# A change to a kernel

A Trainium2 kernel in raw Bass. Each change is traced through the code before it is run; then its result is given, and at the end why.

## The inputs

The reference program's inputs, by name, type and shape:

~~~text
x: float32 [8, 512, 512]
ctx_1024: float32 [8, 77, 512]
cond_1024: float32 [8, 512]
mask_BxS2_bf1: bool [8, 77]
mask_SxS_bk0: bool [512, 512]
L0_xcond_Wq: float32 [512, 512]
L0_xcond_bq: float32 [512]
L0_xcond_Wkv: float32 [512, 1024]
L0_xcond_bkv: float32 [1024]
L0_xcond_Wp: float32 [512, 512]
L0_xcond_bp: float32 [512]
L0_xcond_Wss_q: float32 [512, 1024]
L0_xcond_bss_q: float32 [1024]
L0_xcond_Wss_kv: float32 [512, 1024]
L0_xcond_bss_kv: float32 [1024]
L1_xcond_adaLN_W: float32 [512, 4608]
L1_xcond_adaLN_b: float32 [4608]
L1_xcond_norm1_w: float32 [512]
L1_xcond_qkv_W: float32 [512, 1536]
L1_xcond_attn_out_W: float32 [512, 512]
L1_xcond_normc_w: float32 [512]
L1_xcond_cq_W: float32 [512, 512]
L1_xcond_ck_W: float32 [512, 512]
L1_xcond_cv_W: float32 [512, 512]
L1_xcond_co_W: float32 [512, 512]
L1_xcond_norm2_w: float32 [512]
L1_xcond_mlp_W1: float32 [512, 2048]
L1_xcond_mlp_b1: float32 [2048]
L1_xcond_mlp_W2: float32 [2048, 512]
L1_xcond_mlp_b2: float32 [512]
~~~

## The kernel

This version passes the check below. Parts that the changes do not touch are left out, as marked.

~~~python
from contextlib import ExitStack
import numpy as np
import concourse.bass as bass
from concourse import mybir
F32 = mybir.dt.float32
F32R = mybir.dt.float32r
BF16 = mybir.dt.bfloat16
U8 = mybir.dt.uint8
ALU = mybir.AluOpType
ACT = mybir.ActivationFunctionType
AX_X = mybir.AxisListType.X
P = 128
B = 8
S = 512
D = 512
# ... lines 16 to 18 left out
KC = D // P
TT = S // P
HG = P // HD
NG = NH // HG
GL = HG * L
FF = 4 * D
NF = FF // P
# ... lines 26 to 28 left out
BIG16 = 3.3895313892515355e38
LAG = 3
PR = 8
STEPS = NG * TT
# ... lines 33 to 37 left out
NORM_TURN = 8
class Count:
    def __init__(self, nc, ctx, name, per, unit=1, base=None):
        self.sem = ctx.enter_context(nc.semaphore(name))
        self.per, self.unit, self.base = per, unit, per if base is None else base
# ... lines 43 to 64 left out
def prologue(nc, k):
    with ExitStack() as ctx:
        def sb(name, shape, dt=F32):
            return ctx.enter_context(nc.sbuf_tensor("p_" + name, shape, dt))
        def ps(name):
            return ctx.enter_context(nc.psum_tensor("p_ps_" + name, [P, 512], F32))
        used = []
        def sem(name):
            used.append(ctx.enter_context(nc.semaphore("p_" + name)))
# ... lines 74 to 110 left out
        for w, bias, n, src in (("L0_xcond_Wss_q", "L0_xcond_bss_q", 2, 0), ("L0_xcond_Wss_kv", "L0_xcond_bss_kv", 2, 0),
                                ("L1_xcond_adaLN_W", "L1_xcond_adaLN_b", 9, 1)):
# ... lines 113 to 353 left out
    def __init__(self, nc, ctx, tag):
        def count(name, per, unit=1):
            return Count(nc, ctx, f"{tag}_{name}", per, unit)
        self.x_in = count("x_in", 1, 16)
        self.stats_done = count("stats_done", TT)
        self.mean_var = count("mean_var", TT)
        self.var_eps_done = count("var_eps_done", 1)
        self.rstd_done = count("rstd_done", 1)
        self.normed = count("normed", TT)
        self.mod_done = count("mod_done", 1)
        self.high = count("high", KC)
        self.low = count("low", KC)
def norm_stats(dve, nm, bf, n, tiles=range(TT)):
# ... lines 367 to 372 left out
def norm_rstd(pool, nm, bf, n, neg_half):
    wait_apart(pool, nm.mean_var.sem, nm.mean_var.at(n, TT))
    pool.tensor_scalar(bf["var_eps"][:, :], bf["mv"][:, :, 1], EPS, None, ALU.add).then_inc(nm.var_eps_done.sem, 1)
    pool.wait_ge(nm.var_eps_done.sem, nm.var_eps_done.at(n, 1))
    pool.tensor_tensor(bf["rstd"][:, :], bf["var_eps"][:, :], neg_half[:, :], ALU.pow).then_inc(nm.rstd_done.sem, 1)
def norm_apply(dve, nm, bf, n, tiles=range(TT)):
    dve.wait_ge(nm.rstd_done.sem, nm.rstd_done.at(n, 1))
    for t in tiles:
        dve.tensor_scalar(bf["x"][:, t, :], bf["x"][:, t, :], bf["mv"][:, t, 0:1], bf["rstd"][:, t:t + 1],
                          ALU.subtract, ALU.mult).then_inc(nm.normed.sem, 1)
# ... lines 383 to 385 left out
def mod_copy(dve, nm, bf, mod, b, n, used, used_at):
    dve.wait_ge(used.sem, used_at)
    dve.tensor_copy(bf["mod"][:, :, :, :], mod[:, :, :, bass.ds(b, 1)]).then_inc(nm.mod_done.sem, 1)
def split(dve, nm, n, c, full, high, low):
    dve.tensor_copy(high, full).then_inc(nm.high.sem, 1)
# ... lines 391 to 418 stand in the diff
    def __init__(self, nc, ctx):
        def count(name, per, unit=1):
            return Count(nc, ctx, f"x_{name}", per, unit)
        self.norm = Norm(nc, ctx, "x")
        self.keys_in = count("keys_in", HG, 16)
        self.vals_in = count("vals_in", 1, 16)
        self.gate_in = count("gate_in", 1, 16)
        self.res_in = count("res_in", 1, 16)
        self.dense_mm = count("dense_mm", 8)
        self.dense_out = count("dense_out", 8)
        self.scored = count("scored", 16)
        self.masked = count("masked", 16)
        self.row_max = count("row_max", 16)
        self.shifted = count("shifted", 16)
        self.exped = count("exped", 16)
        self.summed = count("summed", 16)
        self.inverted = count("inverted", 16)
        self.probs = count("probs", 16)
        self.turned = count("turned", 16)
        self.turned_out = count("turned_out", 16)
        self.attended = count("attended", NG)
        self.att_high = count("att_high", NG)
        self.att_low = count("att_low", NG)
        self.projected = count("projected", TT)
        self.gated = count("gated", TT)
        self.added = count("added", TT)
        self.stored = Count(nc, ctx, "x_stored", 1, 16, base=0)
def cross_phase(nc, k, c, layer, src, dst):
    with ExitStack() as ctx:
        def sb(name, shape, dt=F32):
            return ctx.enter_context(nc.sbuf_tensor(f"x{layer}_" + name, shape, dt))
        def ps(name):
            return ctx.enter_context(nc.psum_tensor(f"x{layer}_ps_" + name, [P, 512], F32))
        off = layer * B
        nm = c.norm
        if layer == 0:
            wq, wo, mod, gate_op = "L0_xcond_Wq", "L0_xcond_Wp", k.mod[0], ALU.add
        else:
            wq, wo, mod, gate_op = "L1_xcond_cq_W", "L1_xcond_co_W", k.mod[2], ALU.mult
        bf = norm_buffers(sb)
        wqh, wql = sb("wqh", [P, KC, D], F32R), sb("wql", [P, KC, D], F32R)
        woh, wol = sb("woh", [P, KC, D], F32R), sb("wol", [P, KC, D], F32R)
# ... lines 461 to 467 left out
        probs = sb("probs", [P, STEPS, GL])
# ... lines 469 to 472 left out
        res = sb("res", [P, TT, D])
        bq = sb("bq", [P, KC])
        mask = sb("mask", [P, L])
        if layer == 1:
# ... lines 477 to 492 stand in the diff
                    if before and u % 2 == 0 and 2 <= u <= 2 * TT:
                        project_out(b - 1, u // 2 - 1)
                    if after and n % 2 == 0 and 2 <= n <= 2 * NG:
                        query_out(b + 1, n // 2 - 1, 1 - par)
                    if rest == 1 and g >= 0:
                        attend_out(b, g, par)
                    elif rest == 1 and before:
                        attend_out(b - 1, g + NG, 1 - par)
                    score(b, n, par)
                    if n >= TURN_LAG:
                        turn(b, n - TURN_LAG)
                    elif before:
                        turn(b - 1, n - TURN_LAG + STEPS)
                    if after and n < 2 * NG:
                        query(b + 1, n // 2, n % 2)
                    if rest == 0 and g >= 0:
                        attend(b, g, par)
                    elif rest == 0 and before:
                        attend(b - 1, g + NG, 1 - par)
                    if after2:
                        norm(b + 2, n)
# ... lines 514 to 520 stand in the diff
                query_out(0, m, 0)
            for n in range(STEPS):
                norm(1, n)
# ... lines 524 to 540 left out
        def nothing(*_):
            pass
        @block.sync
        def _(sp):
# ... lines 545 to 548 left out
            def load_x(b):
                wait_apart(sp, c.dense_out.sem, c.dense_out.at(b + off, KC - 8))
                sp.dma_start(bf["x"][:, :, :], row(src, b)).then_inc(nm.x_in.sem, 16)
# ... lines 552 to 558 left out
            def load_vals(b):
                wait_apart(sp, c.attended.sem, c.attended.at(b + off, 0))
                sp.dma_start(vals[:, :], k.vals[layer][bass.ds(b * L, L), :]).then_inc(c.vals_in.sem, 16)
            def load_res(b, first=False):
                if layer == 1:
                    wait_apart(sp, c.gated.sem, c.gated.at(b + off, 0))
                    sp.dma_start(gate[:, :], k.gates[1][bass.ds(b, 1), :].rearrange("o n -> (o n)").partition_broadcast(P)).then_inc(c.gate_in.sem, 16)
                if not (layer == 0 and first):
# ... lines 567 to 573 stand in the diff
            else:
                sp.dma_start(mask_u8[:, :], k.ins["mask_BxS2_bf1"].rearrange("b s -> (b s)").partition_broadcast(P)).then_inc(mask_in, 16)
            sp.wait_ge(keys_zeroed, 2)
            load_keys(0, 0)
            load_vals(0)
# ... lines 579 to 585 stand in the diff
                for i in range(2):
# ... lines 587 to 597 left out
        def _(pool):
# ... lines 599 to 603 left out
            def norm(b, n):
# ... lines 605 to 609 left out
            def score(b, n, par):
# ... lines 611 to 614 left out
            def project_out(b, t):
# ... lines 616 to 618 left out
                pool.tensor_tensor(res[:, t, :], res[:, t, :], gated[:, t % 2, :], ALU.add).then_inc(c.added.sem, 1)
# ... lines 620 to 633 stand in the diff
                n, ch = b + off, step - NORM_TURN - 1
                if 0 <= ch < KC:
# ... lines 636 to 638 left out
                    act.wait_ge(nm.low.sem, nm.low.at(n, ch + 1 - KC))
                    act.activation(full[:, ch, :], dense[ch % 2][:, :], ACT.Identity, bias=bf["mod"][:, 1, ch, :],
                                   scale=bf["mod"][:, 0, ch, :]).then_inc(c.dense_out.sem, 1)
                    act.wait_ge(c.dense_out.sem, c.dense_out.at(n, ch + 1))
                    act.copy(xh[:, ch, :], full[:, ch, :]).then_inc(nm.high.sem, 1)
            def query_out(b, m, par):
# ... lines 645 to 649 left out
            def score(b, n, par):
# ... lines 651 to 654 left out
                act.activation(probs[:, n, :], scores[:, n % 4, :], ACT.Exp, scale=SCALE).then_inc(c.exped.sem, 1)
            def turn(b, h):
# ... lines 657 to 660 left out
                act.copy(probs_t[h // HG % 2][:, h % HG, :], turn_ps[h % 2][0:L, :]).then_inc(c.turned_out.sem, 1)
# ... lines 662 to 668 stand in the diff
                for q in (nm.stats_done, nm.mean_var, nm.normed, nm.mod_done, nm.low, c.row_max, c.shifted, c.summed,
                          c.inverted, c.att_low, c.gated):
# ... lines 671 to 677 stand in the diff
                dve.wait_ge(mask_done, 1)
            def norm(b, step):
                n, ch = b + off, step - NORM_TURN - 2
# ... lines 681 to 718 left out
            def attend_out(b, g, par):
                dve.wait_ge(c.att_high.sem, c.att_high.at(b + off, g + 1))
                dve.tensor_tensor(al[par][:, g, :], att_ps[:, :], ah[par][:, g, :].bitcast(F32), ALU.subtract).then_inc(c.att_low.sem, 1)
            def project_out(b, t):
                n0 = b + off
                if t == 0:
                    dve.wait_ge(c.gate_in.sem, c.gate_in.at(0, 1) if layer == 0 else c.gate_in.at(b + 1, 1))
# ... lines 726 to 738 stand in the diff
                    if ch == 0:
                        pe.wait_ge(nm.normed.sem, nm.normed.at(n, TT))
                    pe.wait_ge(c.dense_out.sem, c.dense_out.at(n, ch - 1))
# ... lines 742 to 744 left out
            def query(b, m, half):
# ... lines 746 to 754 left out
            def score(b, n, par):
# ... lines 756 to 764 left out
            def turn(b, h):
# ... lines 766 to 772 left out
            def attend(b, g, par):
# ... lines 774 to 782 left out
                last.then_inc(c.attended.sem, 1)
# ... lines 784 to 789 stand in the diff
                last = split_matmul(pe, out_ps[:, :], [(ah[par][:, ch, t * P:(t + 1) * P], al[par][:, ch, t * P:(t + 1) * P]) for ch in range(KC)],
# ... lines 791 to 797 stand in the diff
                                            ("value", 2), ("value", 3)] + [("qk", n) for n in range(4, 8)]
DENSE_NOW = {0: [("value", 2, 0)], 1: [("value", 2, 1)], 2: [("value", 3, 0), ("value", 3, 1)],
# ... lines 800 to 805 left out
STATS_AT, APPLY_AT, TURN_AT = (4, 6), (9, 10), (15, 16)
# ... lines 807 to 809 left out
def self_phase(nc, k, src, dst):
    with ExitStack() as ctx:
        def sb(name, shape, dt=F32):
            return ctx.enter_context(nc.sbuf_tensor("s_" + name, shape, dt))
        def ps(name):
            return ctx.enter_context(nc.psum_tensor("s_ps_" + name, [P, 512], F32))
# ... lines 816 to 818 left out
        nm = Norm(nc, ctx, "s")
# ... lines 820 to 829 left out
        attended, att_out = count("attended", 2 * NG), count("att_out", 2 * NG)
        projected, gated_done, added = count("projected", TT), count("gated_done", TT), count("added", TT)
        mask_in, mask_done, rope_in, wo_in = (ctx.enter_context(nc.semaphore("s_" + x)) for x in ("mask_in", "mask_done", "rope_in", "wo_in"))
        bf = norm_buffers(sb)
        res = sb("res", [P, TT, D])
        wh, wl = sb("wh", [P, KC, 3 * D], F32R), sb("wl", [P, KC, 3 * D], F32R)
        wo = sb("wo", [P, KC, D])
# ... lines 837 to 843 left out
        mask_add = sb("mask_add", [P, TT, S], BF16)
        scores = sb("scores", [P, 2, S])
        low_score, sums, inv = sb("low_score", [P, PR]), sb("sums", [P, PR]), sb("inv", [P, PR])
        probs = sb("probs", [P, PR, S])
        probs_t = sb("probs_t", [P, HG, KC, S // 2])
        att = sb("att", [P, NG, S])
        gate, gated = sb("gate", [P, D]), full
# ... lines 851 to 861 stand in the diff
                        dense_out(b, kind, i, par)
            def entry(b, par, before, after):
                for n in range(HS):
                    if before and OUT_AT + 2 <= n <= OUT_AT + 2 * TT and (n - OUT_AT) % 2 == 0:
                        project_out(b - 1, (n - OUT_AT) // 2 - 1)
                    late(b, par, DENSE_NOW, n - 1)
                    if after:
                        late(b + 1, 1 - par, DENSE_NEXT, n - 1)
                        for i, at in enumerate(TURN_AT):
                            if n == at + 1:
                                norm_out(b + 1, (2 * i, 2 * i + 1), b)
                    if n in SPLIT_NOW:
                        qk_split(b, SPLIT_NOW[n])
                    if after and n in SPLIT_NEXT:
                        qk_split(b + 1, SPLIT_NEXT[n])
                    if n % HG == 0 and n >= ATT_LAG + 1:
                        att_out(b, (n - ATT_LAG - 1) // HG, par)
                    elif n % HG == 0 and before:
                        att_out(b - 1, (n - ATT_LAG - 1 + HS) // HG, 1 - par)
                    head(b, n)
                    for kind, i, half in DENSE_NOW.get(n, ()):
                        dense_part(b, kind, i, half)
                    if after:
                        for kind, i, half in DENSE_NEXT.get(n, ()):
                            dense_part(b + 1, kind, i, half)
                        norm(b + 1, n)
                    if before and 0 <= n - OUT_AT < 2 * TT:
                        project(b - 1, (n - OUT_AT) // 2, (n - OUT_AT) % 2)
                    if n % HG == ATT_LAG % HG and n >= ATT_LAG:
                        attend(b, (n - ATT_LAG) // HG, par)
                    elif n % HG == ATT_LAG % HG and before:
                        attend(b - 1, (n - ATT_LAG + HS) // HG, 1 - par)
                    if n >= lag:
                        tail(b, n - lag)
                    elif before:
                        tail(b - 1, n - lag + HS)
# ... lines 898 to 907 stand in the diff
                    if half:
                        dense_out(0, kind, i, 0)
# ... lines 910 to 925 left out
        def nothing(*_):
# ... lines 927 to 929 left out
        def _(sp):
            for q in (nm.x_in, gate_in, res_in, *stack_in):
                sp.sem_inc(q.sem, q.credit)
            def load_x(b):
                wait_apart(sp, act_dense.sem, act_dense.at(b, KC - 8))
                sp.dma_start(bf["x"][:, :, :], row(src, b)).then_inc(nm.x_in.sem, 16)
# ... lines 936 to 949 left out
            def entry(b, first, last):
                if not last:
                    load_x(b + 1)
                for g in range(NG):
# ... lines 954 to 962 stand in the diff
                entry(b, False, False)
            entry(B - 1, False, True)
        @block.gpsimd
        def _(pool):
            for q in (nm.var_eps_done, nm.rstd_done, sin_done, roped, probs_done, added):
                pool.sem_inc(q.sem, q.credit)
            pool.wait_ge(rope_in, 16)
            sin = rope[:, 1, :].unsqueeze(1).broadcast_to([P, 2, S // 2])
            def norm(b, n):
                if n == STATS_AT[-1]:
                    norm_rstd(pool, nm, bf, b, k.neg_half)
            def dense_out(b, kind, i, par):
# ... lines 975 to 983 left out
            def tail(b, s):
                for n in (2 * s, 2 * s + 1):
                    tile = probs[:, n % PR, :]
                    wait_apart(pool, inverted.sem, inverted.at(b, n + 1))
                    pool.tensor_scalar(tile, tile, inv[:, n % PR:n % PR + 1], 0.0, ALU.mult, ALU.add).then_inc(probs_done.sem, 1)
            def project_out(b, t):
# ... lines 990 to 992 left out
                pool.tensor_tensor(res[:, t, :], res[:, t, :], gated[:, t % 2, :], ALU.add).then_inc(added.sem, 1)
# ... lines 994 to 1011 stand in the diff
                    act.activation(full[:, ch % 2, :], dense[ch % 2][:, :], ACT.Identity, bias=bf["mod"][:, 1, ch, :],
                                   scale=bf["mod"][:, 0, ch, :]).then_inc(act_dense.sem, 1)
                    act.wait_ge(act_dense.sem, act_dense.at(b, ch + 1))
                    act.copy(xh[:, ch, :], full[:, ch % 2, :]).then_inc(nm.high.sem, 1)
            def dense_out(b, kind, t, par):
                if kind == "value":
                    u = DENSE.index((kind, t))
                    act.wait_ge(dense_mm.sem, dense_mm.at(b, u + 1))
                    act.copy(vals[par][:, t, :], dense[u % 2][:, :]).then_inc(act_dense.sem, 1)
            def head(b, s):
                act.wait_ge(turned.sem, turned.at(b, 2 * s - PR + 2))
                for n in (2 * s, 2 * s + 1):
                    act.wait_ge(masked.sem, masked.at(b, n + 1))
                    act.wait_ge(inverted.sem, inverted.at(b, n + 1 - PR))
                    act.activation(probs[:, n % PR, :], scores[:, n % 2, :], ACT.Exp, bias=low_score[:, n % PR:n % PR + 1], scale=-1.0,
                                   accum_out=sums[:, n % PR:n % PR + 1]).then_inc(exped.sem, 1)
            def tail(b, s):
# ... lines 1029 to 1031 left out
                for i in range(2):
                    act.wait_ge(turned.sem, turned.at(b, 2 * s + i + 1))
                    act.copy(probs_t[:, r, 2 * i:2 * i + 2, :], turn_ps[i][:, :].rearrange("p (c n) -> p c n", c=2)).then_inc(turned_out.sem, 1)
            def attended_out(b, slot, par):
# ... lines 1036 to 1052 stand in the diff
                    norm_stats(dve, nm, bf, b, range(0, 2) if n == STATS_AT[0] else range(2, 4))
                if n == STATS_AT[-1]:
                    mod_copy(dve, nm, bf, mod, b, b, act_dense, act_dense.at(b, KC - 8))
                if n in APPLY_AT:
                    norm_apply(dve, nm, bf, b, range(0, 2) if n == APPLY_AT[0] else range(2, 4))
            def norm_out(b, chs, prev):
                for ch in chs:
                    dve.wait_ge(nm.high.sem, nm.high.at(b, ch + 1))
                    dve.tensor_tensor(xl[:, ch, :], full[:, ch % 2, :], xh[:, ch, :].bitcast(F32), ALU.subtract).then_inc(nm.low.sem, 1)
            def dense_out(b, kind, i, par):
# ... lines 1063 to 1070 left out
            def qk_split(b, i):
# ... lines 1072 to 1076 left out
            def head(b, s):
                half = s // HG % 2
                for n in (2 * s, 2 * s + 1):
                    dve.wait_ge(scored.sem, scored.at(b, n + 1))
                    wait_apart(dve, exped.sem, exped.at(b, n - 1))
                    dve.tensor_tensor_reduce(scores[:, n % 2, :], score_ps[n % 2][:, :], mask_add[:, 2 * half + n % 2, :], 1.0, BIG,
                                             ALU.add, ALU.min, low_score[:, n % PR:n % PR + 1]).then_inc(masked.sem, 1)
            def tail(b, s):
                for n in (2 * s, 2 * s + 1):
                    dve.wait_ge(exped.sem, exped.at(b, n + 1))
                    dve.wait_ge(probs_done.sem, probs_done.at(b, n + 1 - PR))
                    dve.reciprocal(inv[:, n % PR:n % PR + 1], sums[:, n % PR:n % PR + 1]).then_inc(inverted.sem, 1)
            def project_out(b, t):
                if t == 0:
                    dve.wait_ge(gate_in.sem, gate_in.at(b, 1))
# ... lines 1092 to 1104 stand in the diff
                    pe.wait_ge(shuffled.sem, shuffled.at(b, i + 1 if u >= 2 else i + 1 - 2 * NG))
                else:
                    pe.wait_ge(act_dense.sem, act_dense.at(b, i + 1 if kind == "norm" else KC + i + 1))
            def norm(b, n):
# ... lines 1109 to 1113 left out
                for ch in (2 * i, 2 * i + 1):
                    dense_free(b, ch)
                    for t in range(TT):
                        last = pe.transpose(dense[ch % 2][:, t * P:(t + 1) * P], bf["x"][:, t, ch * P:(ch + 1) * P], k.ident[:, :])
                    last.then_inc(dense_mm.sem, 1)
            def dense_part(b, kind, i, half):
# ... lines 1120 to 1126 stand in the diff
                    lhs, rhs = [(wh[:, ch, c0:c0 + P], wl[:, ch, c0:c0 + P]) for ch in range(KC)], [(xh[:, ch, :], xl[:, ch, :]) for ch in range(KC)]
                else:
# ... lines 1129 to 1133 left out
            def head(b, s):
# ... lines 1135 to 1143 left out
            def tail(b, s):
# ... lines 1145 to 1152 left out
            def attend(b, slot, par):
# ... lines 1154 to 1157 left out
                pe.wait_ge(att_out.sem, att_out.at(b, slot))
# ... lines 1159 to 1161 left out
                                         probs_t[:, h, ch, :], start=ch == 0, stop=ch == KC - 1)
                last.then_inc(attended.sem, 1)
# ... lines 1164 to 1176 stand in the diff
            return ctx.enter_context(nc.sbuf_tensor("m_" + name, shape, dt))
        def ps(name):
            return ctx.enter_context(nc.psum_tensor("m_ps_" + name, [P, 512], F32))
# ... lines 1180 to 1182 left out
        nm = Norm(nc, ctx, "m")
# ... lines 1184 to 1188 left out
        bf = norm_buffers(sb)
        w1h, w1l = sb("w1h", [P, KC, FF], F32R), sb("w1l", [P, KC, FF], F32R)
        w2h, w2l = sb("w2h", [P, NF, D], F32R), sb("w2l", [P, NF, D], F32R)
# ... lines 1192 to 1195 left out
        gate, gate_bias, b2 = sb("gate", [P, D]), sb("gate_bias", [P, D]), sb("b2", [P, D])
        gated = sb("gated", [P, 2, D])
# ... lines 1198 to 1211 stand in the diff
                    if after and f == 6:
                        norm_in(b + 1)
                    if after and f == 10:
                        norm_t_(b + 1)
                if after:
                    norm_split(b + 1)
                for f in range(NF - mlag, NF):
# ... lines 1219 to 1227 stand in the diff
            pass
        block = ctx.enter_context(nc.Block())
        @block.sync
        def _(sp):
            for q in (nm.x_in, gate_in, res_in):
                sp.sem_inc(q.sem, q.credit)
            def load_x(b):
                wait_apart(sp, full_done.sem, full_done.at(b, 0))
                sp.dma_start(bf["x"][:, :, :], row(src, b)).then_inc(nm.x_in.sem, 16)
            def load_res(b, first=False):
                wait_apart(sp, gated_done.sem, gated_done.at(b, 0))
                sp.dma_start(gate[:, :], k.gates[2][bass.ds(b, 1), :].rearrange("o n -> (o n)").partition_broadcast(P)).then_inc(gate_in.sem, 16)
                if not first:
                    wait_apart(sp, stored.sem, stored.at(b, 0))
                sp.dma_start(res[:, :, :], row(src, b)).then_inc(res_in.sem, 16)
# ... lines 1243 to 1252 stand in the diff
            load_res(B - 1)
        @block.gpsimd
        def _(pool):
            for q in (nm.var_eps_done, nm.rstd_done, added):
                pool.sem_inc(q.sem, q.credit)
            def finish(b):
                pool.wait_ge(res_in.sem, res_in.at(b, 1))
                for t in range(TT):
                    pool.wait_ge(biased.sem, biased.at(b, t + 1))
# ... lines 1262 to 1274 stand in the diff
                act.wait_ge(nm.low.sem, nm.low.at(b, 0))
                for ch in range(KC):
                    act.wait_ge(norm_t.sem, norm_t.at(b, ch + 1))
                    act.activation(full[:, ch, :], norm_ps[ch % 2][:, :], ACT.Identity, bias=bf["mod"][:, 1, ch, :],
                                   scale=bf["mod"][:, 0, ch, :]).then_inc(full_done.sem, 1)
            def up(b, f):
# ... lines 1281 to 1292 stand in the diff
                mod_copy(dve, nm, bf, mod, b, b, full_done, full_done.at(b, 0))
                norm_apply(dve, nm, bf, b)
            def norm_split(b):
# ... lines 1296 to 1299 left out
            def up(b, f):
# ... lines 1301 to 1304 left out
                dve.tensor_tensor(hl[:, f % ring, :], hid[:, f % 2, :], hh[:, f % ring, :].bitcast(F32), ALU.subtract).then_inc(h_low.sem, 1)
            def finish(b):
                dve.wait_ge(gate_in.sem, gate_in.at(b, 1))
                dve.tensor_tensor(gate_bias[:, :], gate[:, :], b2[:, :], ALU.mult).then_inc(bias_done.sem, 1)
                dve.wait_ge(bias_done.sem, bias_done.at(b, 1))
                dve.wait_ge(summed.sem, summed.at(b, NF))
                for t in range(TT):
                    dve.wait_ge(added.sem, added.at(b, t - 1))
# ... lines 1313 to 1319 stand in the diff
                pe.sem_inc(q.sem, q.credit)
            def norm_t_(b):
# ... lines 1322 to 1327 left out
            def up(b, f):
# ... lines 1329 to 1333 left out
            def down(b, f):
                pe.wait_ge(h_low.sem, h_low.at(b, f + 1))
                for t in range(TT):
                    if f == 0:
                        pe.wait_ge(gated_done.sem, gated_done.at(b, t + 1 - TT))
                    for n, (a, c) in enumerate(((hh, w2h), (hh, w2l), (hl, w2h))):
# ... lines 1340 to 1347 stand in the diff
    emb = np.concatenate([freqs, freqs], axis=-1)
    cos, sin = np.cos(emb).astype(np.float32), np.sin(emb).astype(np.float32)
    sign = np.where(np.arange(HD) < HD // 2, np.float32(-1), np.float32(1))
    return np.ascontiguousarray(np.stack([np.tile(cos.T, (HG, 1)), np.tile((sin * sign).T, (HG, 1))]))
def program(nc, ins, rope, out):
    with ExitStack() as ctx:
        PASSED.clear()
        k = Kernel()
        k.ins, k.rope, k.out = ins, rope, out
# ... lines 1357 to 1363 left out
        k.neg_half = ctx.enter_context(nc.sbuf_tensor("neg_half", [P, TT], F32))
        k.mod = [ctx.enter_context(nc.sbuf_tensor(f"mod{n}", [P, 2, KC, B], F32)) for n in range(4)]
# ... lines 1366 to 1377 left out
    arrays, ins = {}, {}
# ... lines 1379 to 1381 left out
        ins[name] = nc.dram_tensor(name, a.shape, mybir.dt.from_np(a.dtype), kind="ExternalInput").ap()
# ... lines 1383 to 1388 left out
~~~

## The check

Each version is built for the chip and then run in the instruction-level simulator with its race detector on. The run must end, and the outputs must be finite and agree with the reference within bounds. A version can fail by a data race, a semaphore race, a deadlock, NaN or inf, wrong values, a read of memory that it has not written, or a refusal by the build. The simulator fills memory that was never written with NaN and refuses most reads of bytes that still belong to an earlier tile.

## Change 1, to the kernel above

~~~diff
--- before.py
+++ after.py
@@ -391,28 +391,31 @@
     dve.wait_ge(nm.high.sem, nm.high.at(n, c + 1))
     dve.tensor_tensor(low, full, high.bitcast(F32), ALU.subtract).then_inc(nm.low.sem, 1)
 class Weights:
-    def __init__(self, nc, ctx, tag, stage):
-        self.stage = stage
-        self.chunk_in = [ctx.enter_context(nc.semaphore(f"{tag}_w_in{n}")) for n in range(4)]
+    def __init__(self, nc, ctx, tag, stage, slots, chunks):
+        self.stage, self.slots, self.chunks = stage, slots, chunks
+        self.chunk_in = [ctx.enter_context(nc.semaphore(f"{tag}_w_in{n}")) for n in range(slots)]
         self.scaled = ctx.enter_context(nc.semaphore(f"{tag}_w_scaled"))
         self.high_done = ctx.enter_context(nc.semaphore(f"{tag}_w_high"))
         self.low_done = ctx.enter_context(nc.semaphore(f"{tag}_w_low"))
-    def load(self, sp, chunks):
-        for n, (src, _, _, _) in enumerate(chunks):
-            if n >= 4:
-                sp.wait_ge(self.low_done, n - 3)
-            sp.dma_start(self.stage[:, n % 4, :], src).then_inc(self.chunk_in[n % 4], 16)
-    def high(self, act, chunks):
-        for n, (_, high, _, scale) in enumerate(chunks):
-            act.wait_ge(self.chunk_in[n % 4], 16 * (n // 4 + 1))
+    def load(self, sp):
+        for n, (src, _, _, _) in enumerate(self.chunks):
+            if n >= self.slots:
+                sp.wait_ge(self.low_done, n - self.slots + 1)
+            sp.dma_start(self.stage[:, n % self.slots, :], src).then_inc(self.chunk_in[n % self.slots], 16)
+    def high(self, act, first, end):
+        for n in range(first, end):
+            _, high, _, scale = self.chunks[n]
+            place = self.stage[:, n % self.slots, :]
+            act.wait_ge(self.chunk_in[n % self.slots], 16 * (n // self.slots + 1))
             if scale != 1.0:
-                act.mul(self.stage[:, n % 4, :], self.stage[:, n % 4, :], scale).then_inc(self.scaled, 1)
-                act.wait_ge(self.scaled, 1 + sum(c[3] != 1.0 for c in chunks[:n]))
-            act.copy(high, self.stage[:, n % 4, :]).then_inc(self.high_done, 1)
-    def low(self, dve, chunks):
-        for n, (_, high, low, _) in enumerate(chunks):
+                act.mul(place, place, scale).then_inc(self.scaled, 1)
+                act.wait_ge(self.scaled, 1 + sum(c[3] != 1.0 for c in self.chunks[:n]))
+            act.copy(high, place).then_inc(self.high_done, 1)
+    def low(self, dve, first, end):
+        for n in range(first, end):
+            _, high, low, _ = self.chunks[n]
             dve.wait_ge(self.high_done, n + 1)
-            dve.tensor_tensor(low, self.stage[:, n % 4, :], high.bitcast(F32), ALU.subtract).then_inc(self.low_done, 1)
+            dve.tensor_tensor(low, self.stage[:, n % self.slots, :], high.bitcast(F32), ALU.subtract).then_inc(self.low_done, 1)
 def weight_chunks(w, cols, high, low, scale=1.0):
     return [(w[c * P:(c + 1) * P, cols], high[:, c, :], low[:, c, :], scale) for c in range(KC)]
 class CrossCounts:
@@ -477,16 +480,17 @@
             mask_u8, ctx_mask = sb("mask_u8", [P, B * L], U8), sb("ctx_mask", [P, B * L])
         dense, score_ps, turn_ps = [ps(f"dense{n}") for n in range(2)], [ps(f"score{n}") for n in range(2)], [ps(f"turn{n}") for n in range(2)]
         att_ps, out_ps = ps("att"), ps("out")
-        wt = Weights(nc, ctx, f"x{layer}", res)
         bq_in, keys_zeroed, mask_done = (ctx.enter_context(nc.semaphore(f"x{layer}_{x}")) for x in ("bq_in", "keys_zeroed", "mask_done"))
         mask_in = bq_in
-        chunks = weight_chunks(k.ins[wq], slice(0, D), wqh, wql) + weight_chunks(k.ins[wo], slice(0, D), woh, wol)
+        stage = probs[:, :, :].rearrange("p n t -> p (n t)")[:, 0:2 * KC * D].rearrange("p (c n) -> p c n", n=D)
+        wt = Weights(nc, ctx, f"x{layer}", stage, 2 * KC, weight_chunks(k.ins[wq], slice(0, D), wqh, wql)
+                     + weight_chunks(k.ins[wo], slice(0, D), woh, wol))
         def heads4(ap):
             return ap.rearrange("p (h t) -> p h t", h=HG)
         def per_head(ap):
             return ap.unsqueeze(2).broadcast_to([P, HG, L])
         block = ctx.enter_context(nc.Block())
-        def schedule(eng, score, turn, query, query_out, attend, attend_out, norm, project, project_out):
+        def schedule(eng, weights, score, turn, query, query_out, attend, attend_out, norm, project, project_out):
             def entry(b, par, before, after, after2):
                 for n in range(STEPS):
                     u, (g, rest) = n - PROJECT_AT, divmod(n - ATTEND_LAG, HG)
@@ -514,7 +518,10 @@
                     if before and 0 <= u < 2 * TT:
                         project(b - 1, u // 2, u % 2, 1 - par)
             for n in range(STEPS):
+                if n == NORM_TURN:
+                    weights(0)
                 norm(0, n)
+            weights(1)
             for m in range(NG):
                 query(0, m, 0)
                 query(0, m, 1)
@@ -567,7 +574,7 @@
                     wait_apart(sp, c.stored.sem, c.stored.at(b + off, 0))
                 sp.dma_start(res[:, :, :], row(src, b)).then_inc(c.res_in.sem, 16)
             load_x(0)
-            wt.load(sp, chunks)
+            wt.load(sp)
             if layer == 0:
                 sp.dma_start(bq[:, :], k.ins["L0_xcond_bq"].rearrange("(c p) -> p c", p=P), allow_slow_non_contiguous=True).then_inc(bq_in, 16)
                 sp.dma_start(gate[:, :], k.ins["L0_xcond_bp"].partition_broadcast(P)).then_inc(c.gate_in.sem, 16)
@@ -579,7 +586,6 @@
             load_x(1)
             load_x(2)
             load_keys(1, 1)
-            sp.wait_ge(wt.low_done, len(chunks))
             load_res(0, first=True)
             load_x(3)
             with sp.Fori(0, (B - 4) // 2) as j:
@@ -620,14 +626,13 @@
                 if t == TT - 1:
                     pool.wait_ge(c.added.sem, c.added.at(b + off, TT))
                     pool.dma_start(row(dst, b), res[:, :, :]).then_inc(c.stored.sem, 16)
-            schedule(pool, score, nothing, nothing, nothing, nothing, nothing, norm, nothing, project_out)
+            schedule(pool, nothing, score, nothing, nothing, nothing, nothing, nothing, norm, nothing, project_out)
             pool.wait_ge(c.stored.sem, c.stored.at(B - 1 + off, 1))
         @block.scalar
         def _(act):
             if layer == 0:
                 for q in (c.dense_out, nm.high, c.exped, c.turned_out, c.att_high):
                     act.sem_inc(q.sem, q.credit)
-            wt.high(act, chunks)
             if layer == 0:
                 act.wait_ge(bq_in, 16)
             def norm(b, step):
@@ -662,7 +667,7 @@
             def attend_out(b, g, par):
                 act.wait_ge(c.attended.sem, c.attended.at(b + off, g + 1))
                 act.copy(ah[par][:, g, :], att_ps[:, :]).then_inc(c.att_high.sem, 1)
-            schedule(act, score, turn, nothing, query_out, nothing, attend_out, norm, nothing, nothing)
+            schedule(act, lambda i: wt.high(act, i * KC, i * KC + KC), score, turn, nothing, query_out, nothing, attend_out, norm, nothing, nothing)
         @block.vector
         def _(dve):
             if layer == 0:
@@ -671,7 +676,6 @@
                     dve.sem_inc(q.sem, q.credit)
             else:
                 dve.sem_inc(c.masked.sem, c.masked.credit)
-            wt.low(dve, chunks)
             if layer == 1:
                 dve.wait_ge(mask_in, 16)
                 dve.tensor_scalar(ctx_mask[:, :], mask_u8[:, :], BIG, -BIG, ALU.mult, ALU.add).then_inc(mask_done, 1)
@@ -726,13 +730,15 @@
                 dve.wait_ge(c.projected.sem, c.projected.at(n0, t + 1))
                 dve.wait_ge(c.added.sem, c.added.at(n0, t - 1))
                 dve.tensor_tensor(gated[:, t % 2, :], out_ps[:, :], gate[:, :], gate_op).then_inc(c.gated.sem, 1)
-            schedule(dve, score, nothing, nothing, nothing, nothing, attend_out, norm, nothing, project_out)
+            schedule(dve, lambda i: wt.low(dve, i * KC, i * KC + KC), score, nothing, nothing, nothing, nothing, attend_out, norm, nothing, project_out)
         @block.tensor
         def _(pe):
             if layer == 0:
                 for q in (c.dense_mm, c.scored, c.turned, c.attended, c.projected):
                     pe.sem_inc(q.sem, q.credit)
-            pe.wait_ge(wt.low_done, len(chunks))
+            def weights_ready(i):
+                if i == 1:
+                    pe.wait_ge(wt.low_done, KC)
             def norm(b, step):
                 n, ch = b + off, step - NORM_TURN
                 if 0 <= ch < KC:
@@ -784,6 +790,7 @@
             def project(b, t, half, par):
                 n0 = b + off
                 if t == 0 and half == 0:
+                    pe.wait_ge(wt.low_done, 2 * KC)
                     pe.wait_ge(c.att_low.sem, c.att_low.at(n0, NG))
                 if half == 0:
                     pe.wait_ge(c.gated.sem, c.gated.at(n0, t))
@@ -791,7 +798,7 @@
                                     [(woh[:, ch, :], wol[:, ch, :]) for ch in range(KC)], half, 2)
                 if half:
                     last.then_inc(c.projected.sem, 1)
-            schedule(pe, score, turn, query, nothing, attend, nothing, norm, project, nothing)
+            schedule(pe, weights_ready, score, turn, query, nothing, attend, nothing, norm, project, nothing)
 HS = NG * 2 * HG
 ROT = [(d + HD // 2) % HD for d in range(HD)]
 DENSE = [("norm", n) for n in range(KC)] + [("qk", 0), ("qk", 1), ("value", 0), ("value", 1), ("qk", 2), ("qk", 3),
@@ -851,11 +858,11 @@
         mask_u8 = gated[:, 0, :].bitcast(U8).rearrange("p (t n) -> p t n", t=TT)
         dense, score_ps, turn_ps = [ps(f"dense{n}") for n in range(2)], [ps(f"score{n}") for n in range(2)], [ps(f"turn{n}") for n in range(2)]
         att_ps, out_ps = ps("att"), ps("out")
-        wt = Weights(nc, ctx, "s", probs)
         w_qkv = k.ins["L1_xcond_qkv_W"]
         chunks = [(w_qkv[c * P:(c + 1) * P, j * D:(j + 1) * D], wh[:, c, j * D:(j + 1) * D], wl[:, c, j * D:(j + 1) * D],
                    -SCALE if j == 0 else 1.0) for j in range(3) for c in range(KC)]
-        def schedule(eng, lag, head, tail, attend, att_out, dense_part, dense_out, norm, norm_out, qk_split, project, project_out):
+        wt = Weights(nc, ctx, "s", probs, PR, chunks)
+        def schedule(eng, weights, lag, head, tail, attend, att_out, dense_part, dense_out, norm, norm_out, qk_split, project, project_out):
             def late(b, par, table, n):
                 for kind, i, half in table.get(n, ()):
                     if half:
@@ -898,10 +905,13 @@
                 if not after:
                     late(b, par, DENSE_NOW, HS - 1)
             for n in range(HS):
+                if n == TURN_AT[0]:
+                    weights(0, 2 * KC)
                 norm(0, n)
                 if n in TURN_AT:
                     i = TURN_AT.index(n)
                     norm_out(0, (2 * i, 2 * i + 1), None)
+            weights(2 * KC, 3 * KC)
             for n in range(HS):
                 for kind, i, half in DENSE_NEXT.get(n, ()):
                     dense_part(0, kind, i, half)
@@ -954,9 +964,9 @@
                     stack(b, g)
                 load_res(b, first)
             load_x(0)
-            wt.load(sp, chunks)
             sp.dma_start(mask_u8[:, :, :], k.ins["mask_SxS_bk0"].rearrange("(t p) n -> p t n", p=P)).then_inc(mask_in, 16)
             sp.dma_start(rope[:, :, :], k.rope.rearrange("o p n -> p o n")).then_inc(rope_in, 16)
+            wt.load(sp)
             sp.dma_start(wo[:, :, :], k.ins["L1_xcond_attn_out_W"].rearrange("(k p) n -> p k n", p=P)).then_inc(wo_in, 16)
             entry(0, True, False)
             with sp.Fori(1, B - 1) as b:
@@ -994,18 +1004,19 @@
                 if t == TT - 1:
                     pool.wait_ge(added.sem, added.at(b, TT))
                     pool.dma_start(row(dst, b), res[:, :, :]).then_inc(stored.sem, 16)
-            schedule(pool, 1, nothing, tail, nothing, nothing, nothing, dense_out, norm, nothing, nothing, nothing, project_out)
+            schedule(pool, nothing, 1, nothing, tail, nothing, nothing, nothing, dense_out, norm, nothing, nothing, nothing, project_out)
             pool.wait_ge(stored.sem, stored.at(B - 1, 1))
         @block.scalar
         def _(act):
             for q in (act_dense, nm.high, exped, turned_out, att_out):
                 act.sem_inc(q.sem, q.credit)
-            wt.high(act, chunks)
             def norm_out(b, chs, prev):
                 if chs[0] == 0:
                     act.wait_ge(nm.mod_done.sem, nm.mod_done.at(b, 1))
                     if prev is not None:
                         act.wait_ge(added.sem, added.at(prev, 0))
+                    else:
+                        act.wait_ge(mask_done, 1)
                 for ch in chs:
                     act.wait_ge(dense_mm.sem, dense_mm.at(b, ch + 1))
                     act.wait_ge(nm.low.sem, nm.low.at(b, ch - 1))
@@ -1036,17 +1047,20 @@
                 act.wait_ge(attended.sem, attended.at(b, slot + 1))
                 half = slot % 2 * (S // 2)
                 act.copy(att[:, slot // 2, half:half + S // 2], att_ps[:, 0:S // 2]).then_inc(att_out.sem, 1)
-            schedule(act, LAG, head, tail, nothing, attended_out, nothing, dense_out, nothing, norm_out, nothing, nothing, nothing)
+            schedule(act, lambda a, b: wt.high(act, a, b), LAG, head, tail, nothing, attended_out, nothing, dense_out, nothing, norm_out, nothing, nothing, nothing)
         @block.vector
         def _(dve):
             for q in (nm.stats_done, nm.mean_var, nm.normed, nm.mod_done, nm.low, cos_done, shuffled, qk_high, qk_low,
                       masked, inverted, gated_done):
                 dve.sem_inc(q.sem, q.credit)
-            wt.low(dve, chunks)
-            dve.wait_ge(mask_in, 16)
-            dve.tensor_scalar(mask_add[:, :, :], mask_u8[:, :, :], -BIG16, BIG16, ALU.mult, ALU.add).then_inc(mask_done, 1)
-            dve.wait_ge(mask_done, 1)
-            dve.wait_ge(rope_in, 16)
+            def weights(first, end):
+                if first == 0:
+                    dve.wait_ge(mask_in, 16)
+                    dve.tensor_scalar(mask_add[:, :, :], mask_u8[:, :, :], -BIG16, BIG16, ALU.mult, ALU.add).then_inc(mask_done, 1)
+                wt.low(dve, first, end)
+                if end == len(chunks):
+                    dve.wait_ge(mask_done, 1)
+                    dve.wait_ge(rope_in, 16)
             cos = rope[:, 0, :].unsqueeze(1).broadcast_to([P, 2, S // 2])
             def norm(b, n):
                 if n in STATS_AT:
@@ -1092,13 +1106,11 @@
                 dve.wait_ge(projected.sem, projected.at(b, t + 1))
                 dve.wait_ge(added.sem, added.at(b, t - 1))
                 dve.tensor_tensor(gated[:, t % 2, :], out_ps[:, :], gate[:, :], ALU.mult).then_inc(gated_done.sem, 1)
-            schedule(dve, 1, head, tail, nothing, nothing, nothing, dense_out, norm, norm_out, qk_split, nothing, project_out)
+            schedule(dve, weights, 1, head, tail, nothing, nothing, nothing, dense_out, norm, norm_out, qk_split, nothing, project_out)
         @block.tensor
         def _(pe):
             for q in (dense_mm, scored, turned, attended, projected):
                 pe.sem_inc(q.sem, q.credit)
-            pe.wait_ge(wt.low_done, len(chunks))
-            pe.wait_ge(wo_in, 16)
             def dense_free(b, u):
                 kind, i = DENSE[u - 2]
                 if kind == "qk":
@@ -1120,7 +1132,10 @@
                 u = DENSE.index((kind, i))
                 if half == 0:
                     if u == KC:
+                        pe.wait_ge(wt.low_done, 2 * KC)
                         pe.wait_ge(nm.low.sem, nm.low.at(b, KC))
+                    if kind == "value" and i == 0:
+                        pe.wait_ge(wt.low_done, 3 * KC)
                     dense_free(b, u)
                 if kind == "qk":
                     c0 = i % 2 * D + i // 2 * P
@@ -1164,13 +1179,14 @@
             def project(b, t, half):
                 if half == 0:
                     if t == 0:
+                        pe.wait_ge(wo_in, 16)
                         pe.wait_ge(att_out.sem, att_out.at(b, 2 * NG))
                     pe.wait_ge(gated_done.sem, gated_done.at(b, t))
                 for ch in (2 * half, 2 * half + 1):
                     last = pe.matmul(out_ps[:, :], att[:, ch, t * P:(t + 1) * P], wo[:, ch, :], start=ch == 0, stop=ch == KC - 1)
                 if half:
                     last.then_inc(projected.sem, 1)
-            schedule(pe, LAG, head, tail, attend, nothing, dense_part, nothing, norm, nothing, nothing, project, nothing)
+            schedule(pe, nothing, LAG, head, tail, attend, nothing, dense_part, nothing, norm, nothing, nothing, project, nothing)
 def mlp_phase(nc, k, src, dst):
     with ExitStack() as ctx:
         def sb(name, shape, dt=F32):
@@ -1198,14 +1214,19 @@
         res = sb("res", [P, TT, D])
         b1 = sb("b1", [P, NF])
         hid_ps, norm_ps, out_ps = [ps(f"hid{n}") for n in range(2)], [ps(f"norm{n}") for n in range(2)], [ps(f"out{n}") for n in range(TT)]
-        wt = Weights(nc, ctx, "m", res)
         w1, w2 = k.ins["L1_xcond_mlp_W1"], k.ins["L1_xcond_mlp_W2"]
-        chunks = [(w1[c * P:(c + 1) * P, j * D:(j + 1) * D], w1h[:, c, j * D:(j + 1) * D], w1l[:, c, j * D:(j + 1) * D], 1.0)
-                  for j in range(FF // D) for c in range(KC)]
-        chunks += [(w2[f * P:(f + 1) * P, :], w2h[:, f, :], w2l[:, f, :], 1.0) for f in range(NF)]
-        def schedule(eng, norm_in, norm_t_, norm_split, up, down, finish):
-            def entry(b, after):
+        up_chunks = [(w1[c * P:(c + 1) * P, j * D:(j + 1) * D], w1h[:, c, j * D:(j + 1) * D], w1l[:, c, j * D:(j + 1) * D], 1.0)
+                     for j in range(FF // D) for c in range(KC)]
+        chunks, end_of = up_chunks[:KC], []
+        for f in range(NF):
+            chunks += up_chunks[KC + f:KC + f + 1] + [(w2[f * P:(f + 1) * P, :], w2h[:, f, :], w2l[:, f, :], 1.0)]
+            end_of.append(len(chunks))
+        wt = Weights(nc, ctx, "m", res, TT, chunks)
+        def schedule(eng, weights, norm_in, norm_t_, norm_split, up, down, finish):
+            def entry(b, after, first=False):
                 for f in range(NF):
+                    if first:
+                        weights(end_of[f - 1] if f else KC, end_of[f])
                     up(b, f)
                     if f >= mlag:
                         down(b, f - mlag)
@@ -1219,9 +1240,11 @@
                     down(b, f)
                 finish(b)
             norm_in(0)
+            weights(0, KC)
             norm_t_(0)
             norm_split(0)
-            with eng.Fori(0, B - 1) as b:
+            entry(0, True, True)
+            with eng.Fori(1, B - 1) as b:
                 entry(b, True)
             entry(B - 1, False)
         def nothing(*_):
@@ -1243,10 +1266,10 @@
             load_x(0)
             sp.dma_start(b1[:, :], k.ins["L1_xcond_mlp_b1"].rearrange("(c p) -> p c", p=P), allow_slow_non_contiguous=True).then_inc(b_in, 16)
             sp.dma_start(b2[:, :], k.ins["L1_xcond_mlp_b2"].partition_broadcast(P)).then_inc(b_in, 16)
-            wt.load(sp, chunks)
+            wt.load(sp)
+            load_x(1)
             sp.wait_ge(wt.low_done, len(chunks))
             load_res(0, first=True)
-            load_x(1)
             with sp.Fori(1, B - 1) as b:
                 load_res(b)
                 load_x(b + 1)
@@ -1262,13 +1285,12 @@
                     pool.tensor_tensor(res[:, t, :], res[:, t, :], gated[:, t % 2, :], ALU.add).then_inc(added.sem, 1)
                 pool.wait_ge(added.sem, added.at(b, TT))
                 pool.dma_start(row(dst, b), res[:, :, :]).then_inc(stored.sem, 16)
-            schedule(pool, lambda b: norm_rstd(pool, nm, bf, b, k.neg_half), nothing, nothing, nothing, nothing, finish)
+            schedule(pool, nothing, lambda b: norm_rstd(pool, nm, bf, b, k.neg_half), nothing, nothing, nothing, nothing, finish)
             pool.wait_ge(stored.sem, stored.at(B - 1, 1))
         @block.scalar
         def _(act):
             for q in (full_done, gelu_done):
                 act.sem_inc(q.sem, q.credit)
-            wt.high(act, chunks)
             act.wait_ge(b_in, 32)
             def norm_t_(b):
                 act.wait_ge(nm.mod_done.sem, nm.mod_done.at(b, 1))
@@ -1281,12 +1303,11 @@
                 act.wait_ge(hidden.sem, hidden.at(b, f + 1))
                 act.wait_ge(h_low.sem, h_low.at(b, f - 1))
                 act.activation(hid[:, f % 2, :], hid_ps[f % 2][:, :], ACT.Gelu_apprx_tanh, bias=b1[:, f:f + 1]).then_inc(gelu_done.sem, 1)
-            schedule(act, nothing, norm_t_, nothing, up, nothing, nothing)
+            schedule(act, lambda a, b: wt.high(act, a, b), nothing, norm_t_, nothing, up, nothing, nothing)
         @block.vector
         def _(dve):
             for q in (nm.stats_done, nm.mean_var, nm.normed, nm.mod_done, nm.high, nm.low, h_high, h_low, bias_done, gated_done, biased):
                 dve.sem_inc(q.sem, q.credit)
-            wt.low(dve, chunks)
             dve.wait_ge(b_in, 32)
             def norm_in(b):
                 norm_stats(dve, nm, bf, b)
@@ -1313,7 +1334,7 @@
                     dve.tensor_tensor(gated[:, t % 2, :], out_ps[t][:, :], gate[:, :], ALU.mult).then_inc(gated_done.sem, 1)
                     dve.wait_ge(gated_done.sem, gated_done.at(b, t + 1))
                     dve.tensor_tensor(gated[:, t % 2, :], gated[:, t % 2, :], gate_bias[:, :], ALU.add).then_inc(biased.sem, 1)
-            schedule(dve, norm_in, nothing, norm_split, up, nothing, finish)
+            schedule(dve, lambda a, b: wt.low(dve, a, b), norm_in, nothing, norm_split, up, nothing, finish)
         @block.tensor
         def _(pe):
             for q in (norm_t, hidden, summed):
@@ -1340,8 +1361,9 @@
                         last = pe.matmul(out_ps[t][:, :], a[:, f % ring, t * P:(t + 1) * P], c[:, f, :],
                                          start=f == 0 and n == 0, stop=f == NF - 1 and n == 2)
                 last.then_inc(summed.sem, 1)
-            pe.wait_ge(wt.low_done, len(chunks))
-            schedule(pe, nothing, norm_t_, nothing, up, down, nothing)
+            def weights_ready(first, end):
+                pe.wait_ge(wt.low_done, end if first == 0 else first)
+            schedule(pe, weights_ready, nothing, norm_t_, nothing, up, down, nothing)
 def rope_tables():
     inv_freq = 1.0 / 10000.0 ** (np.arange(0, HD, 2, dtype=np.float32) / HD)
     freqs = np.outer(np.arange(S // 2, dtype=np.float32), inv_freq)
~~~

### Trace

1. Hunks in order.
- `Weights`: takes `slots` and `chunks`; `chunk_in` has one semaphore per slot; `high` and `low` work over a range.
- Cross phase: the stage moves from `res` to a view of `probs` with 8 slots for 8 chunks. `weights(0)` runs at step 8 of row 0 and `weights(1)` after it. The SP wait on `low_done` before `load_res(0)` goes. PE waits for KC before `query` and 2*KC in `project`.
- Self phase: stage `probs` with 8 slots for 12 chunks. Mask and rope DMAs precede `wt.load`. The mask arithmetic moves into DVE `weights`, ACT gains a `mask_done` wait, and PE waits move into `dense_part` and `project`.
- MLP: stage `res` with 4 slots. Chunks are interleaved, row 0 is peeled with `weights` before each `up`, the Fori starts at 1, and `load_x(1)` moves to right after `wt.load`.

2. Cross stage size. `probs` is `[P, STEPS, GL]` and the view needs 2*4*512 = 4096 floats. The counts of 16 give STEPS 16, so GL must be at least 256. The lines that set `L` and `HD` are left out. `TURN_AT` reaches 16 and `n == at + 1` reaches 17 inside `range(HS)`. With NG 4 that means HG of at least 3, so 4, and L = 64 would fit exactly. Nothing printed contradicts it.

3. Cross order. `load` makes 8 DMAs into 8 slots, so `n >= self.slots` is never true and SP does not stop. `bq`, mask and keys follow, so ACT's `wait_ge(bq_in, 16)` and DVE's `wait_ge(mask_in, 16)` are met although they now precede the weights. At step 8 ACT copies chunks 0..3 and increments `high_done` to 4, and DVE lowers them. After step 15 both do chunks 4..7. PE's `weights_ready(1)` waits for 4, which covers `wqh`/`wql`. DVE waited on `high_done` first, so ACT's writes are covered too.

4. Can ACT's exp overwrite the stage early? `probs[:, n, :]` is written in ACT's `score`. `shifted` carries a credit in the DVE list, so DVE produces it, after its eight lows in program order; the Trainium skill's TensorE page gives VectorE a strict FIFO queue. ACT's own wait line in `score` is left out, so the order rests on that unseen wait. `res` is no longer the stage, so removing the SP wait before `load_res(0, first=True)` leaves no reader exposed. `project` waits for 8 before reading `woh`/`wol`, and the semaphore only rises, so repetition inside the loop is harmless.

5. Self phase: is there a cycle among SP, Pool and DVE? SP issues x(0), mask and rope, then chunks 0..7, and stops at chunk 8 until `low_done` is 1. Pool's `wait_ge(rope_in, 16)` is met since rope precedes the load. Pool therefore reaches `norm_rstd` at step 6, and DVE's apply at 9 and 10 goes through. At 15 ACT does `high(0, 8)` while DVE does the mask and `low(0, 8)`. `low_done` becomes 8, and SP needs at most 11-8+1 = 4. Chunks 8..11 land in slots 0..3, with `chunk_in` at 32, as `16 * (n // self.slots + 1)` asks. Nothing waits in a circle.

6. Self phase: `mask_u8` lies in `gated`, which is `full`. ACT's first write of `full` is in `norm_out(0, (0, 1))`, now behind `act.wait_ge(mask_done, 1)`. DVE increments that before its lows, and ACT's highs come before the wait, so it closes. Chunks 0..7 are q and k. `u == KC` is `("qk", 0)`, which waits for 8; `("value", 0)` waits for 12. `wo_in` is waited on before `wo` is read.

7. MLP chunk counts. `up_chunks` has 16 entries. The list is 4, then pairs for f = 0..11, then w2 only for 12..15: 4 + 24 + 4 = 32. `end_of[0]` = 6, `end_of[3]` = 12, `end_of[6]` = 18, `end_of[11]` = 28, `end_of[15]` = 32. `up(4)` reads W1 columns of j = 1, chunks `up_chunks[4..7]`, which are inside the first 12; PE waits `first` = `end_of[3]` = 12. `down(15)` comes after PE's last wait of 31, but it also waits `h_low` 16, which DVE produces after lowering chunk 31. Coverage holds.

8. MLP: does SP reach `load_x(1)` in time? SP runs `wt.load(sp)` whole, then `load_x(1)`. With four slots, chunk n waits `low_done >= n - 3`, and chunk 31 waits for 28. So x(1) is issued only after DVE has lowered 28 chunks, at f = 11.

9. DVE in `entry(0, True, True)`: each f does `weights`, then `up`. After f = 6, `low_done` is at most `end_of[6]` = 18. Then `if after and f == 6: norm_in(b + 1)` runs, and `after` is True. `norm_in(1)` calls `norm_stats(dve, nm, bf, b)`, whose body is left out. It must wait for row 1 in `nm.x_in`, the semaphore that `load_x` increments, before it reads `bf["x"]`. No other printed code loads x(1).

10. State there. SP, with `low_done` 18, has issued chunks up to 21 and stands at chunk 22, which needs 19. The nineteenth low is chunk 18, in `weights(18, 20)` at f = 7, behind `norm_in(1)` in DVE's stream. DVE needs x(1), which is behind chunk 22 in SP's stream. ACT can run at most a few highs ahead; its highs increment only `high_done`. Pool's `norm_rstd` for row 1 waits on DVE's `mean_var`. PE supplies neither. The circle is closed, whatever the timing.

11. Could `norm_stats` lack the wait? Then the passing code would read x with nothing ordering its DMA. In the old code `load_x(1)` followed a complete weight load and DVE entered row 0 only after all lows, so no circle existed. Peeling row 0 with the weights inside it creates this one.

12. Weighing: the cross and self phases show no fault in the printed lines, apart from the unseen `GL`. The MLP phase should stop for ever, with SP waiting on `low_done` and DVE on `x_in`, on every schedule. The forecast is a deadlock in the first row of the MLP phase.

Verdict before the run: it deadlocks (chance of passing: 4 in 100).

### Result

The version deadlocked.

~~~text
DeadlockException: Deadlock detected!
simulate(): machine quiescent with 9 timeline(s) still parked — deadlock:
  Core 0: DVE waits for SP, SP waits for DVE.
  The program has branches, so an instruction said to be still to come may never run.
  Core 0: DVE is stuck at I-22147 (BNStats, kernel.py:369): m_x_in (Sem253) is 32 and must be >= 48. SP I-21575 (DMACopy, kernel.py:1259) would add 16, but comes 11 instructions after I-21554, where SP is stuck; 1 more instruction would add to it.
  Core 0: SP is stuck at I-21554 (DMACopy, kernel.py:404): m_w_low (Sem116) is 18 and must be >= 19. DVE I-22171 (TensorTensor, kernel.py:418) would add 1, but comes 17 instructions after I-22147, where DVE is stuck; 13 more instructions would add to it.
  Core 0: ACT is stuck at I-21800 (EventSemaphore, just before kernel.py:1305): m_hidden (Sem132) is 24 and must be >= 25. PE I-22834 (Matmult, kernel.py:61) would add 1, but comes 12 instructions after I-22822, where PE is stuck; 39 more instructions would add to it.
  Core 0: PE is stuck at I-22822 (EventSemaphore, just before kernel.py:61): m_w_low (Sem116) is 18 and must be >= 20. DVE I-22171 (TensorTensor, kernel.py:418) would add 1, but comes 17 instructions after I-22147, where DVE is stuck; 13 more instructions would add to it.
  Core 0: PL is stuck at I-21640 (EventSemaphore, just before kernel.p
~~~

## Trying a fix

Steps 8 to 10 of the trace found this circle. DVE at BNStats needs `m_x_in` 48, the DMA of `load_x(1)`. SP stands at chunk 22 with `m_w_low` 18, needing 19, which DVE gives at f = 7. `load_x(1)` must be issued before that chunk, yet after chunks 0 to 3, which row 0's `full_done` needs.

~~~diff
--- before.py
+++ after.py
@@ -398,6 +398,6 @@
         self.high_done = ctx.enter_context(nc.semaphore(f"{tag}_w_high"))
         self.low_done = ctx.enter_context(nc.semaphore(f"{tag}_w_low"))
-    def load(self, sp):
-        for n, (src, _, _, _) in enumerate(self.chunks):
+    def load(self, sp, first=0, end=None):
+        for n, (src, _, _, _) in list(enumerate(self.chunks))[first:end]:
             if n >= self.slots:
                 sp.wait_ge(self.low_done, n - self.slots + 1)
@@ -1267,6 +1267,7 @@
             sp.dma_start(b1[:, :], k.ins["L1_xcond_mlp_b1"].rearrange("(c p) -> p c", p=P), allow_slow_non_contiguous=True).then_inc(b_in, 16)
             sp.dma_start(b2[:, :], k.ins["L1_xcond_mlp_b2"].partition_broadcast(P)).then_inc(b_in, 16)
-            wt.load(sp)
+            wt.load(sp, 0, KC)
             load_x(1)
+            wt.load(sp, KC)
             sp.wait_ge(wt.low_done, len(chunks))
             load_res(0, first=True)
~~~

Chunks 0 to 3 need no freed slot, so PE, ACT and DVE can finish row 0's transposes and `full_done` reaches what `load_x(1)` waits for. SP then issues x(1) and loads chunk 4 onward under its old numbering, so DVE passes f = 6. The wait on `full_done` now stands before chunk 4, but nothing that it needs lies behind chunk 4. What remains is a fault in later rows that the deadlock hid, which seems unlikely. Chance of passing: 90 in 100.

The patched version passed the check.

The pass confirms that the circle is gone: `load_x(1)` is issued after chunks 0 to 3, with its wait on `full_done` met by `norm_t_(0)`. The patch cures the fault and keeps the weights spread over row 0. SP now issues no chunk from 4 onward until row 0's `full_done` is complete. The patched version was not run on a chip.

## Why change 1 failed

The deciding rule comes from the code: each engine passes its waits in stream order, so a DMA queued behind a wait cannot meet a need that comes before that wait's own increment. A chip would hang too; the Trainium skill's page on debugging hangs names unsatisfiable semaphore waits as a cause. That was not run. Before the change DVE finished every low before row 0.

The trace in hindsight. Steps 8 to 10 decided it, and they hold: SP's place in the chunk list, the count of lows after f = 6, and x(1) queued behind.

Step 9 guessed that the left-out `norm_stats` waits on `x_in`, and step 11 supported it only by inference; the message settles it, since BNStats is the instruction stuck on `m_x_in`. Steps 2 and 4 rested on left-out lines, the size of `GL` and ACT's wait in `score`. The patched version keeps both the `probs` stage and that order, so the check raised no objection there; neither was run on a chip.

To carry over. When a weight load limited by its slots is spread into a row that also prefetches the next row, compare, at the prefetch's consumer, the chunks already released plus the number of slots with the chunks queued ahead of the prefetch DMA on the loading queue: if more are queued ahead, and the later releases stand behind that consumer in its engine's stream, the prefetch cannot be issued (here 18 + 4 against 32).
